# A change to a kernel

A Trainium2 kernel in raw Bass. Each change is traced through the code before it is run; then its result is given, and at the end why.

## The inputs

From the reference program:

~~~python
kernel_name = 'mk_vit_tower_cls_d1_tok_img1024_r4_c0a0ec'
~~~

The reference program's inputs, by name, type and shape:

~~~text
x: float32 [128, 3, 64, 64]
cls_tok: float32 [1, 1, 256]
L0_tok_W: float32 [256, 768]
L0_tok_b: float32 [256]
L0_tok_pos_emb: float32 [16, 256]
L0_attn_wq: float32 [256, 256]
L0_attn_wk_a: float32 [64, 256]
L0_attn_wk_b: float32 [256, 64]
L0_attn_wv_a: float32 [64, 256]
L0_attn_wv_b: float32 [256, 64]
L0_attn_wo: float32 [256, 256]
L0_ffn_Wq: float32 [256, 1024]
L0_ffn_bq: float32 [1024]
L0_ffn_Wk: float32 [256, 1024]
L0_ffn_bk: float32 [1024]
L0_ffn_Wv: float32 [256, 1024]
L0_ffn_bv: float32 [1024]
L0_ffn_Wr: float32 [256, 16]
L0_ffn_br: float32 [16]
L0_ffn_Wo: float32 [256, 256]
L0_ffn_bo: float32 [256]
~~~

## The kernel

This version passes the check below. Parts that the changes do not touch are left out, as marked.

~~~python
from contextlib import ExitStack
import concourse.bass as bass
from concourse import mybir
ALU = mybir.AluOpType
ACT = mybir.ActivationFunctionType
AX_X = mybir.AxisListType.X
F32 = mybir.dt.float32
F16 = mybir.dt.float16
I32 = mybir.dt.int32
P = 128
B = 128
D = 256
KT = D // P
NPATCH = 16
NTOK = NPATCH + 1
# ... lines 16 to 19 left out
NSLOT = 4
EPS = 1e-5
BANK = 512
QROW = 32
IPG = P // QROW
NGRP = B // IPG
CHUNKS = [[0]] + [[4 * c + 1 + i for i in range(4)] for c in range(NPATCH // 4)]
UG = 2
UI = UG * IPG
NU = NGRP // UG
HH = NH1 // 2
ROWH = HH * NTOK
TP = IPG
NTILE = (B * NSLOT + NE * (TP - 1)) // TP
GR = 7
GU = 2 * GR
PU = GU * TP
NV = NTILE // GU
NPAIR = NTILE * TP
assert NV * GU == NTILE
TCOL = TP * NTOK
# ... lines 41 to 47 left out
XS, WS = 16.0, 64.0
# ... lines 49 to 52 left out
for _name, _n in (("ident", P), ("own_head", HH), ("even", 1), ("odd", 1), ("eps", 1), ("eps_scaled", 1), ("cos", D), ("sin", D),
                  ("before", P), ("one", P), ("tri", NE * NE), ("tile_starts", B // TP), ("pair", NPAIR),
                  ("row", 1), ("slot", NSLOT * NE), ("br", NE)):
# ... lines 56 to 60 left out
def free(ap, *dims):
    return bass.AP(ap.tensor, ap.offset, [tuple(ap.ap[0])] + [tuple(d) for d in dims])
def flat(ap):
    return ap.rearrange("p a b -> p (a b)")
def build(nc, a, out, pair_rows):
    with ExitStack() as ctx:
        wsplit = nc.dram_tensor("wsplit", (NE, P, WHEAD), F16, kind="Internal").ap()
        def sb(name, cols, dt=F32):
            return ctx.enter_context(nc.sbuf_tensor(name, [P, cols], dt))
        def sem(name):
            return ctx.enter_context(nc.semaphore(name))
# ... lines 72 to 79 left out
        _bd_words = GU * TCOL
        bd_odd = r1[:, _bd:_bd + _bd_words].bitcast(F16).rearrange("p (x g n) -> p x g n", x=2, g=GU)
        _xg = KT * 2 * PU * QROW
# ... lines 83 to 86 left out
        og = r1[:, _og:_og + NSLOT * NTOK * HD2].rearrange("p (s n) -> p s n", s=NSLOT)
# ... lines 88 to 111 left out
        k2 = r3[:, _k2:_k2 + GU * TCOL].bitcast(F16).rearrange("p (u n) -> p u n", u=2)
        _k2l = _k2 + GU * TCOL
        k2l = r3[:, _k2l:_k2l + GU * TCOL].bitcast(F16).rearrange("p (u n) -> p u n", u=2)
        k2l32 = r3[:, _k2l:_k2l + GU * TCOL]
        _pT = _k2l + GU * TCOL
        p2Tx = r3[:, _pT:_pT + 2 * GU * QROW].bitcast(F16).rearrange("p (u x g q) -> p u x g q", u=2, x=2, g=GU)
# ... lines 118 to 125 left out
        bvT = sb("bvT", KT * NSLOT * NE)[:, :].rearrange("p (k e) -> p k e", k=KT)
        pick_row = sb("pick_row", NE)
        quad = sb("quad", IPG)
# ... lines 129 to 137 left out
        pairs_of = sb("pairs_of", NPAIR, F16)
# ... lines 139 to 158 left out
        xs = sb("xs", 2 * D)[:, :].rearrange("p (u d) -> p u d", u=2)
        mx = sb("mx", 2 * 32)[:, :].rearrange("p (u b) -> p u b", u=2)
        rs = sb("rs", 2 * 32)[:, :].rearrange("p (u b) -> p u b", u=2)
        rinv = sb("rinv", 2 * 32)[:, :].rearrange("p (u b) -> p u b", u=2)
        odd_part = sb("odd_part", 2 * 136)[:, :].rearrange("p (f n) -> p f n", f=2)
        msumT = sb("msumT", KT * P)[:, :].rearrange("p (k n) -> p k n", k=KT)
# ... lines 165 to 170 stand in the diff
            return ps[:, i * BANK + lo:i * BANK + hi]
        def const(name):
            lo, hi = CONSTS[name]
            return cst[:, lo:hi]
        ident = const("ident")
# ... lines 176 to 195 left out
        bd_ready = sem("bd_ready")
        bd_last = sem("bd_last")
# ... lines 198 to 251 left out
        route = sem("route")
        mask_ready = sem("mask_ready")
        ranks_done = sem("ranks_done")
        compared = sem("compared")
        head_col = sem("head_col")
        head_row = sem("head_row")
# ... lines 258 to 263 stand in the diff
        fill_act = sem("fill_act")
        fill_dve = sem("fill_dve")
        qk_done = sem("qk_done")
        q2_ready = sem("q2_ready")
        q2_low = sem("q2_low")
        k2_ready = sem("k2_ready")
        k2_low = sem("k2_low")
        k2_twice = sem("k2_twice")
        v2_low = sem("v2_low")
        pT_high = sem("pT_high")
        pT_low = sem("pT_low")
# ... lines 275 to 282 left out
        pv2_done = sem("pv2_done")
        o2_ready = sem("o2_ready")
        o2_stored = [sem(f"o2_stored{i}") for i in range(2)]
        og_ready = [sem(f"og_ready{s}") for s in range(NSLOT)]
        og2_dve = sem("og2_dve")
        og2_act = sem("og2_act")
        og_turned = sem("og_turned")
        ogT_high = sem("ogT_high")
        ogT_ready = sem("ogT_ready")
        wo2_high = sem("wo2_high")
        wo2_split = sem("wo2_split")
# ... lines 294 to 299 stand in the diff
        HALF_PROJ = NPROJ // 2
        SPREAD = TCOL // 16 * 16
        def rows_of(v, first, rows, lo=0, n=GU):
            return bass.AP(pair_rows.tensor, (v * PU + IPG * lo) * PITCH + first * HD2,
                           [(HD2, rows), (IPG * PITCH, n), (1, HD2)])
        def stores(i):
# ... lines 306 to 319 left out
        def bd_of(v):
            return bd_odd if v % 2 else bd_even
        def xg_of(v):
            return (xg_odd if v // 2 % 2 else xg_even)[:, :, PU * QROW * (v % 2):]
        def fill_bank(at):
            return at % 4 if at < NFILL else at % 2
        def turn_bank(k, i):
            return i % 2 if k else i
        def turned_heads(k, i, x):
            lo, n = P * BATCHES[i][0], P * len(BATCHES[i])
            return ogT1[:, i % 2, x, 0:n] if k else ogT0[:, x, lo:lo + n]
# ... lines 331 to 336 stand in the diff
        FILLS = []
        for u in range(0, NV, 2):
            FILLS += [(u, 2, (k,), first, 4) for k in range(2 * KT) for first in range(0, NTOK - 1, 4)]
            FILLS += [(u, 2, tuple(range(2 * KT)), NTOK - 1, 1)]
        ON_ACT = [at % 3 != 1 for at in range(NFILL)]
# ... lines 342 to 356 left out
        def fill_ends(at):
            u, units, ks, first, n = FILLS[at]
            if len(ks) > 1:
                return (free(xg_of(u)[:, 0, first:], (2 * PU * QROW, len(ks)), (QROW, PU * units)),
                        free(bank(fill_bank(at)), (PU * units, len(ks)), (1, PU * units)))
            return (free(xg_of(u)[:, ks[0], first:], (QROW, PU * units), (1, n)),
                    free(bank(fill_bank(at)), (1, PU * units), (PU * units, n)))
        block = ctx.enter_context(nc.Block())
        @block.sync
        def _(sp):
# ... lines 367 to 397 left out
            for s in range(NSLOT):
# ... lines 399 to 417 left out
            def weights_of(words, g):
                head = (words[g // PACKED] >> (HEAD_BITS * (g % PACKED))) % NE
                return split_rows[bass.ds(head * (P * WHEAD), P * WHEAD)].rearrange("(p n) -> p n", p=P)
# ... lines 421 to 426 left out
            def store_rows(v):
                sp.wait_ge(o2_ready, 2 * (v + 1))
                sp.dma_start(rows_of(v, 0, SPREAD), o2[0:SPREAD, v % 2]).then_inc(o2_stored[v % 2], 16)
                sp.dma_start(rows_of(v, SPREAD, TCOL - SPREAD), o2[SPREAD:TCOL, v % 2]).then_inc(o2_stored[v % 2], 16)
# ... lines 431 to 438 left out
            for lo in (0, GR):
                sp.wait_ge(o2_ready, 2 * (NV - 1) + lo // GR + 1)
                sp.dma_start(rows_of(NV - 1, 0, SPREAD, lo, GR), o2[0:SPREAD, (NV - 1) % 2, lo:lo + GR])\
                    .then_inc(o2_stored[(NV - 1) % 2], 16)
# ... lines 443 to 448 left out
        def _(pool):
# ... lines 450 to 458 left out
            def bias(n):
                pool.tensor_tensor(h[:, n, :], h[:, n, :], tokb[:, :], ALU.add).then_inc(hb_ready, 1)
            def rotate(w, i):
                pool.tensor_tensor(w[:, 0, :], w[:, 0, :], const("cos"), ALU.mult).then_inc(turning, 1)
                pool.tensor_tensor(w[:, 1, :], w[:, 1, :], const("sin"), ALU.mult).then_inc(turning, 1)
                pool.wait_ge(turning, 2 * i + 2)
                pool.tensor_tensor(w[:, 0, :], w[:, 0, :], w[:, 1, :], ALU.add).then_inc(rotated, 1)
# ... lines 466 to 477 left out
            def expand(u):
                if u >= 2:
                    pool.wait_ge(s_done, u - 1)
                pool.tensor_tensor(
                    free(kx[:, u % 2, 0, :], (ROWH, UI), (NTOK, HH), (1, NTOK)),
                    free(kr[:, 0, UI * NTOK * u:], (NTOK, UI), (0, HH), (1, NTOK)),
                    free(const("own_head"), (0, UI), (1, HH), (0, NTOK)), ALU.mult).then_inc(kx0_ready, 1)
            def normalise(u):
                pool.wait_ge(rinv_ready, u + 1)
                pool.tensor_tensor(p1[:, u % 2, :, 0:NTOK], p1[:, u % 2, :, 0:NTOK],
                                   free(rinv[:, u % 2, :], (1, 32), (0, NTOK)), ALU.mult).then_inc(norm_done, 1)
# ... lines 489 to 494 left out
            for u in range(NU):
                if u + 2 < NU:
# ... lines 497 to 504 left out
            def clear_gaps(u):
                pool.memset(free(xg_even[:, 0, PU * QROW * u + NTOK:], (2 * PU * QROW, 2 * KT), (QROW, PU), (1, 1)),
                            0.0).then_inc(xg_clear, 1)
                pool.memset(free(xg_even32[:, PU * QROW // 2 * u + NTOK // 2 + 1:], (PU * QROW, 2 * KT), (QROW // 2, PU),
                                 (1, QROW // 2 - NTOK // 2 - 1)), 0.0).then_inc(xg_clear, 1)
            def clear_odd_gaps(k):
                pool.memset(free(xg_odd[:, k, NTOK:], (QROW, 4 * PU), (1, 1)), 0.0).then_inc(xg_clear, 1)
                pool.memset(free(xg_odd32[:, PU * QROW * k + NTOK // 2 + 1:], (QROW // 2, 4 * PU),
                                 (1, QROW // 2 - NTOK // 2 - 1)), 0.0).then_inc(xg_clear, 1)
            gaps = (QROW, 2 * GU * IPG), (1, QROW - NTOK)
# ... lines 515 to 521 left out
            def add_bias(n):
                pool.tensor_tensor(h[:, n, :], h[:, n, :], bo[:, :], ALU.add).then_inc(hbo_ready, 1)
            def biased(v):
                return min(NTOK, max(0, 2 * (v - 1)))
            def keys_twice(v, r):
# ... lines 527 to 534 left out
                elif (v, r) == (NV - 1, 1):
                    pool.wait_ge(pT_high, NV - 1)
                elif r == 1:
                    pool.wait_ge(bd_ready, 4 * (v - 1) + 1)
                elif biased(v):
                    pool.wait_ge(hbo_ready, biased(v))
                else:
                    pool.wait_ge(bd_ready, 4 * (v - 1))
                lo, n = GR * TCOL * r, GR * TCOL
                pool.tensor_copy(k2[0:HD2, v % 2, lo:lo + n], k2[HD2:P, v % 2, lo:lo + n]).then_inc(k2_twice, 1)
            def split_high(v):
                pool.wait_ge(k2_twice, min(2 * v + 3, 2 * NV))
                pool.wait_ge(p2T_ready, v + 1)
                if v >= 2:
                    pool.wait_ge(bd_ready, 4 * (v - 1))
                pool.tensor_copy(free(p2Tx[:, v % 2, 0], (QROW, GU), (1, NTOK)),
                                 free(p2T[:, v % 2], (QROW, GU), (1, NTOK))).then_inc(pT_high, 1)
            def split_low(v):
                if v == NV - 2:
                    pool.wait_ge(k2_twice, 2 * NV)
                pool.wait_ge(pT_high, v + 1)
                pool.tensor_tensor(free(p2Tx[:, v % 2, 1], (QROW, GU), (1, NTOK)),
                                   free(p2T[:, v % 2], (QROW, GU), (1, NTOK)),
                                   free(p2Tx[:, v % 2, 0], (QROW, GU), (1, NTOK)), ALU.subtract).then_inc(pT_low, 1)
            def block_diagonal(v, r, x):
                pool.wait_ge(pT_low if x else pT_high, v + 1)
                if v >= 2:
                    pool.wait_ge(pv2_done, 2 * (v - 2) + r + 1)
# ... lines 563 to 568 stand in the diff
                if v >= 1:
# ... lines 570 to 575 stand in the diff
                    clear_odd_gaps(KT)
                if v >= 1:
                    pool.wait_ge(k2_twice, 2 * v + 2)
                    block_diagonal(v - 1, 0, 1)
                    block_diagonal(v - 1, 1, 0)
                    block_diagonal(v - 1, 1, 1)
                if v == 1:
                    pool.wait_ge(bo_ready, 1)
                for n in range(biased(v), biased(v + 1)):
                    add_bias(n)
                keys_twice(v + 1, 0)
            split_high(NV - 2)
            keys_twice(NV - 1, 1)
            split_low(NV - 2)
# ... lines 590 to 608 stand in the diff
                i = (turned_pairs(c - 1) if c else 0) + k
                act.wait_ge(xn_turned, i + 1)
                if c >= 2:
                    act.wait_ge(proj_in, 4 * (c - 2) + 2)
                    act.wait_ge(lat_in, c - 1)
                n = min(2, len(CHUNKS[c]) - 2 * k) * P
                nc.scalar.activation(free(xnT[:, c % 2, 0, 2 * P * k:], (512, KT), (1, n)),
                                     free(bank(2 + k), (256, KT), (1, n)), ACT.Copy).then_inc(xnT_ready, 1)
            def project_out(r):
                act.wait_ge(proj_in, r + 1)
                chunk = CHUNKS[r // 4]
                nc.scalar.activation(free((qr if r % 4 < 2 else kr)[:, r % 2, chunk[0]:], (1, len(chunk)), (NTOK, B)),
                                     free(bank(4 + r % 4), (P, len(chunk)), (1, P)), ACT.Copy).then_inc(proj_act, 1)
# ... lines 622 to 626 left out
            def latents_out(c):
                chunk = CHUNKS[c]
                act.wait_ge(lat_in, c + 1)
                for g in range(UG):
                    nc.scalar.activation(
                        free(lat[:, chunk[0] + P * g:], (1, len(chunk)), (QROW * UI, NU), (QROW, IPG)),
                        free(bank(2, g), (P, len(chunk)), (UI, NU), (UG, IPG)), ACT.Copy).then_inc(lat_ready, 1)
            def split_high(s):
                act.wait_ge(ld[f"w{s}"], 16)
                nc.scalar.activation(wring[:, NE // 2 * (s % 2):NE // 2 * (s % 2 + 1), s // 2, 0, :],
                                     wst[:, s, :].rearrange("p (e d) -> p e d", e=NE // 2), ACT.Copy, scale=WS)\
# ... lines 638 to 661 left out
            nc.scalar.activation(wb[:, :], braw[:, 0:P], ACT.Copy, scale=WS).then_inc(b_high, 1)
            project_out(4 * (len(CHUNKS) - 1) + 2)
            def v1_out(r):
                act.wait_ge(v_in, r + 1)
                nc.scalar.activation(free(v1[:, 2 * r, :], (1, BANK)), bank(4 + r % 4), ACT.Copy).then_inc(v_act, 1)
            def expand(u):
                if u >= 2:
                    act.wait_ge(s_done, u - 1)
                for e in range(HH):
                    lo = CONSTS["own_head"][0] + e
                    nc.scalar.activation(free(kx[:, u % 2, 1, e * NTOK:], (ROWH, UI), (1, NTOK)),
                                         free(kr[:, 1, UI * NTOK * u:], (NTOK, UI), (1, NTOK)), ACT.Copy,
                                         scale=cst[:, lo:lo + 1]).then_inc(kx1_ready, 1)
# ... lines 675 to 684 left out
            v1_out(10)
            def odd_heads(u):
                act.wait_ge(pv_done, IPG * (u + 1))
                if u >= 1:
                    act.wait_ge(oT_ready, 2 * u)
                nc.scalar.activation(free(odd_part[:, 0, :], (136, 2), (NTOK, UI), (1, NTOK)),
# ... lines 691 to 702 stand in the diff
                    v1_out(12)
                    v1_out(14)
            nc.scalar.activation(ident16[:, :], ident, ACT.Copy).then_inc(small, 1)
            for i in range(NTOK + 2):
                if i >= 2:
                    n = i - 2
# ... lines 709 to 711 left out
                    nc.scalar.activation(xs[:, n % 2, :], h[:, n, :], ACT.Identity, bias=shift[:, n:n + 1],
                                         scale=rstd[:, NTOK + n:NTOK + n + 1]).then_inc(xs_ready, 1)
                if i < NTOK:
                    at = NTOK + i
                    act.wait_ge(mv2_ready, i + 1)
                    nc.scalar.activation(sd[:, at:at + 1], mv[:, at, 1:2], ACT.Sqrt, bias=const("eps_scaled"),
                                         scale=XS ** -2).then_inc(sd2_ready, 1)
                if i >= 2:
                    act.wait_ge(xs_ready, n + 1)
                    nc.scalar.activation(xh[:, n, :], xs[:, n % 2, :], ACT.Copy).then_inc(xh_ready, 1)
# ... lines 722 to 726 left out
            nc.scalar.activation(bv_out, bank(5, 0, D)[0:HD2], ACT.Copy).then_inc(bv_out_ready, 1)
            act.wait_ge(wo1_done, NTOK)
            def fill_out(at):
# ... lines 730 to 735 left out
                nc.scalar.activation(dst, src, ACT.Copy).then_inc(fill_act, 1)
# ... lines 737 to 741 left out
            def q_out(v, r):
# ... lines 743 to 748 left out
                nc.scalar.activation(free(q2[0:HD2, v % 2, GR * r, :], (P, GR), (QROW, IPG), (1, NTOK)),
                                     free(bank(2 + r)[0:HD2], (TCOL, GR), (NTOK, IPG), (1, NTOK)), ACT.Copy,
                                     scale=1 / (XS * WS)).then_inc(q2_ready, 1)
            def k_high(v, r):
# ... lines 753 to 756 left out
                lo, n = GR * TCOL * r, GR * TCOL
                nc.scalar.activation(k2[HD2:P, v % 2, lo:lo + n], bank(2 + r, 0, n)[HD2:P], ACT.Copy,
                                     scale=1 / (XS * WS)).then_inc(k2_ready, 1)
            def v_out(v, r):
                act.wait_ge(v2_in, 2 * v + r + 1)
                if v >= 2:
                    act.wait_ge(pv2_done, 2 * (v - 2) + r + 1)
                    act.wait_ge(v2_low, 2 * (v - 2) + r + 1)
                nc.scalar.activation(v2[:, v % 2, 0, GR * r:GR * r + GR, 0:HD2], free(bank(4), (HD2, GR), (1, HD2)), ACT.Copy,
                                     scale=1 / (XS * WS)).then_inc(v2_ready, 1)
            def pick(v):
# ... lines 768 to 770 left out
                for j in range(IPG):
                    rows = slice(QROW * j, QROW * j + QROW)
                    nc.scalar.activation(free(p2[rows, v % 2, 0, :], (GR * QROW, 2), (QROW, GR), (1, NTOK)),
                                         free(bank(5, NTOK * j)[rows], (BANK, 2), (TCOL, GR), (1, NTOK)),
                                         ACT.Copy).then_inc(picked, 1)
            def store_rows(v):
                act.wait_ge(o2_ready, 2 * (v + 1))
                act.dma_start(rows_of(v, 0, SPREAD), o2[0:SPREAD, v % 2]).then_inc(o2_stored[v % 2], 16)
                act.dma_start(rows_of(v, SPREAD, TCOL - SPREAD), o2[SPREAD:TCOL, v % 2]).then_inc(o2_stored[v % 2], 16)
            def exponent(v):
                act.wait_ge(sub2_done, v + 1)
                nc.scalar.activation(p2[:, v % 2, :, 0:NTOK], p2[:, v % 2, :, 0:NTOK], ACT.Exp,
                                     scale=HD2 ** -0.5).then_inc(exp2_done, 1)
# ... lines 784 to 786 left out
            for v in range(NV - 1):
# ... lines 788 to 797 left out
                if v == 0:
                    act.wait_ge(slots_turned, 1)
                    nc.scalar.activation(slotsT, bank(7, 0, P)[0:HD2], ACT.Copy).then_inc(slotsT_ready, 1)
                v_out(v, 0)
# ... lines 802 to 805 left out
                fills_out(v, 7)
                v_out(v, 1)
            pick(NV - 2)
            k_high(NV - 1, 0)
            exponent(NV - 2)
            q_out(NV - 1, 0)
            k_high(NV - 1, 1)
            q_out(NV - 1, 1)
            v_out(NV - 1, 0)
            pick(NV - 1)
            exponent(NV - 1)
            v_out(NV - 1, 1)
            for x in range(2):
                act.wait_ge(pT_low if x else pT_high, NV)
                if x == 0:
                    act.wait_ge(pv2_done, 2 * (NV - 2))
                for i in range(IPG):
                    nc.scalar.activation(free(bd_of(NV - 1)[:, x, GR, NTOK * i:], (TCOL, GR), (1, NTOK)),
                                         free(p2Tx[:, (NV - 1) % 2, x, GR], (QROW, GR), (1, NTOK)), ACT.Copy,
                                         scale=quad[:, i:i + 1]).then_inc(bd_last, 1)
            act.wait_ge(ld["late"], LATE)
            nc.scalar.activation(free(wo2x[:, 0, 0, :], (1, KT * D)), free(wo2[:, 0, :], (1, KT * D)), ACT.Copy,
                                 scale=WS).then_inc(wo2_high, 1)
            for lo in (0, GR):
                act.wait_ge(o2_ready, 2 * (NV - 1) + lo // GR + 1)
                act.dma_start(rows_of(NV - 1, SPREAD, TCOL - SPREAD, lo, GR),
# ... lines 832 to 838 stand in the diff
                        .then_inc(og2_act, 1)
                for i, batch in enumerate(BATCHES):
                    e = len(BATCHES) * k + i
                    act.wait_ge(og_turned, e + 1)
                    if k == 1 and i >= 2:
                        act.wait_ge(wo2_done, BATCHES[i - 2][-1] + 1)
                    n = P * len(batch)
                    nc.scalar.activation(turned_heads(k, i, 0), bank(turn_bank(k, i), 0, n), ACT.Copy, scale=XS)\
                        .then_inc(ogT_high, 1)
        @block.vector
        def _(dve):
            dve.memset(ps[:, 0:4 * BANK], 0.0).then_inc(ps_clear, 1)
            def norm_stats(n):
                if n:
                    dve.wait_ge(embedded, n)
                    dve.wait_ge(hb_ready, n)
                    dve.tensor_tensor(h[:, n, :], bank((n - 1) % 2, 0, D), h[:, n, :], ALU.add).then_inc(h_ready, 1)
# ... lines 856 to 859 left out
            def norm_out(n):
# ... lines 861 to 866 left out
                dve.tensor_scalar(xn[:, n % 8, :], h[:, n, :], mv[:, n, 0:1], rstd[:, n:n + 1],
                                  ALU.subtract, ALU.mult).then_inc(xn_ready, 1)
# ... lines 869 to 880 left out
            def split_low(s):
                dve.wait_ge(w_high, s + 1)
                own = slice(NE // 2 * (s % 2), NE // 2 * (s % 2 + 1))
                dve.scalar_tensor_tensor(out=wring[:, own, s // 2, 1, :],
                                         in0=wst[:, s, :].rearrange("p (e d) -> p e d", e=NE // 2), scalar=WS,
                                         in1=wring[:, own, s // 2, 0, :], op0=ALU.mult, op1=ALU.subtract)\
# ... lines 887 to 912 left out
            dve.scalar_tensor_tensor(out=wb[low_rows, :], in0=braw[low_rows, 0:P], scalar=WS, in1=wb[low_rows, :],
                                     op0=ALU.mult, op1=ALU.subtract).then_inc(b_split, 1)
            def v_out(r):
                dve.wait_ge(v_in, r + 1)
                dve.tensor_copy(free(v1[:, 2 * r, :], (1, BANK)), bank(4 + r % 4)).then_inc(v_dve, 1)
            dve.wait_ge(w_low, 4)
            for r in range(1, 8, 2):
                v_out(r)
            def scores(u):
                return free(bank(2 * (u % 2)), (BANK, 2), (NTOK, 16), (1, NTOK))
            def soft_in(u):
                dve.wait_ge(s_done, u + 1)
                dve.tensor_reduce(mx[:, u % 2, :], scores(u), AX_X, ALU.max).then_inc(mx_ready, 1)
                dve.wait_ge(mx_ready, u + 1)
                if u >= 2:
                    dve.wait_ge(p1T_ready, u - 1)
                dve.tensor_tensor(free(p1[:, u % 2], (512, 2), (32, 16), (1, NTOK)), scores(u),
                                  free(mx[:, u % 2, :], (16, 2), (1, 16), (0, NTOK)),
                                  ALU.subtract).then_inc(sub_done, 1)
            dve.wait_ge(v_in, NGRP // 4)
            for i in range(NU + 3):
                if 2 <= i < NU + 2:
                    u = i - 2
                    dve.wait_ge(norm_done, u + 1)
                    if u >= 2:
# ... lines 938 to 943 stand in the diff
                    dve.tensor_reduce(rs[:, u % 2, :], p1[:, u % 2, :, 0:NTOK], AX_X, ALU.add).then_inc(rs_ready, 1)
                    dve.wait_ge(rs_ready, u + 1)
# ... lines 946 to 956 stand in the diff
                    dve.wait_ge(v_in, NGRP // 2)
                if i >= 3:
                    u = i - 3
                    dve.wait_ge(odd_ready, u + 1)
                    for f in range(2):
                        dve.scalar_tensor_tensor(
# ... lines 963 to 966 left out
                            op0=ALU.mult, op1=ALU.add).then_inc(oT_ready, 1)
            dve.wait_ge(ld["cst_rest"], 16)
            dve.tensor_tensor(pick_row[:, :], ident[:, 0:NE], ident[:, QROW:QROW + NE], ALU.add).then_inc(made, 1)
            dve.tensor_reduce(quad[:, :], ident.rearrange("p (j n) -> p j n", j=IPG), AX_X, ALU.add).then_inc(made, 1)
            dve.scalar_tensor_tensor(out=head_part[:, :], in0=ident[:, 0:NE], scalar=1 / XS,
                                     in1=const("pair")[:, 0:NE], op0=ALU.mult, op1=ALU.mult).then_inc(made, 1)
            def residual(n):
                dve.wait_ge(wo1_done, n + 1)
                dve.tensor_tensor(h[:, n, :], bank(n % 4, 0, D), h[:, n, :], ALU.add).then_inc(h2_ready, 1)
# ... lines 976 to 981 left out
            def scale(n):
                dve.wait_ge(sd2_ready, n + 1)
                dve.reciprocal(rstd[:, NTOK + n:NTOK + n + 1], sd[:, NTOK + n:NTOK + n + 1]).then_inc(rstd2_ready, 1)
            def shift_of(n):
                dve.wait_ge(rstd2_ready, n + 1)
                dve.scalar_tensor_tensor(out=shift[:, n:n + 1], in0=mv[:, NTOK + n, 0:1], scalar=-1.0,
                                         in1=rstd[:, NTOK + n:NTOK + n + 1], op0=ALU.mult, op1=ALU.mult)\
                    .then_inc(shift_ready, 1)
            for n in range(NTOK + 2):
                if n < NTOK:
                    residual(n)
                if n >= 2:
                    scale(n - 2)
# ... lines 995 to 1001 left out
            dve.tensor_reduce(sd[:, 0:1], head_part[:, :], AX_X, ALU.add).then_inc(made, 1)
            dve.wait_ge(made, 4)
            dve.wait_ge(bits_placed, PACKED + 2)
            dve.tensor_scalar(head16[:, :], bit_place[:, :], sd[:, 0:1], None, ALU.mult).then_inc(made, 1)
# ... lines 1006 to 1013 left out
            over, inv, overs, at_slot = rt[:, 176:192], rt[:, 192:193], rt[:, 193:194], rt[:, 196:200]
# ... lines 1015 to 1017 left out
            hot = rt[:, 832:832 + NPAIR]
            placed = rt[:, 832 + NPAIR:832 + NPAIR + NSLOT * NE]
# ... lines 1020 to 1023 left out
            step(dve.scalar_tensor_tensor(out=logits, in0=bank(6, 0, NE), scalar=1 / (NTOK * XS),
                                          in1=const("br"), op0=ALU.mult, op1=ALU.add))
# ... lines 1026 to 1028 left out
            step(dve.tensor_scalar(dist, ex, inv, None, ALU.mult))
            step(dve.max(top[:, :], dist))
            fourth = top[:, NSLOT - 1:NSLOT]
# ... lines 1032 to 1034 left out
            step(dve.tensor_reduce(overs, over, AX_X, ALU.add))
            dve.wait_ge(compared, 2)
            step(dve.tensor_tensor_scan(taken, zeros[:, :], level, overs, ALU.add, ALU.add))
            step(dve.scalar_tensor_tensor(out=taken, in0=taken, scalar=float(NSLOT), in1=level,
                                          op0=ALU.is_le, op1=ALU.mult))
            dve.tensor_tensor(chosen, over, taken, ALU.add).then_inc(mask_ready, 1)
            dve.wait_ge(mask_ready, 1)
            step(dve.tensor_tensor_scan(taken, zeros[:, :], chosen, 0.0, ALU.add, ALU.add))
            step(dve.tensor_tensor(slot, taken, chosen, ALU.subtract))
            dve.wait_ge(ranks_done, 1)
            step(dve.tensor_scalar(count, bank(7, 0, NE), (TP - 1) / 2, QUADS, ALU.add, ALU.add))
            step(dve.tensor_tensor_scan(end, minus_quads[:, :], count, 0.0, ALU.add, ALU.add))
            step(dve.scalar_tensor_tensor(out=base, in0=end, scalar=QUADS, in1=count, op0=ALU.add, op1=ALU.subtract))
            both = ((NE, 2), (1, NE))
            step(dve.tensor_tensor(free(sq1, *both), free(base, *both), free(pick_row[:, :], (0, 2), (1, NE)), ALU.mult))
            step(dve.tensor_reduce(span, free(sq1, *both), AX_X, ALU.add))
            tile_pair = free(const("pair"), (TP, NTILE))
            step(dve.tensor_scalar(sq2[:, 0:NTILE], tile_pair, span[:, 0:1], XS, ALU.is_ge, ALU.mult))
            dve.scalar_tensor_tensor(out=tile_head[:, :], in0=tile_pair, scalar=span[:, 1:2],
                                     in1=sq2[:, 0:NTILE], op0=ALU.is_lt, op1=ALU.mult).then_inc(head_col, 1)
            dve.wait_ge(ranks_done, 2)
            step(dve.tensor_tensor(place, base, in_head, ALU.add))
            step(dve.tensor_tensor(place, place, chosen, ALU.mult))
            dve.wait_ge(head_row, 1)
            dve.tensor_copy(heads[0:1, :], bank(7, 64, 64 + WORDS * NV)[0:1]).then_inc(heads_ready, 1)
            by_slot = ((NE, NSLOT), (1, NE))
            step(dve.tensor_tensor(free(sl, *by_slot), free(slot, (0, NSLOT), (1, NE)),
                                   free(const("slot"), *by_slot), ALU.is_equal))
            step(dve.tensor_tensor(free(placed, *by_slot), free(sl, *by_slot), free(place, (0, NSLOT), (1, NE)),
                                   ALU.mult))
            step(dve.tensor_reduce(at_slot, free(placed, *by_slot), AX_X, ALU.add))
            dve.tensor_copy(idx[:, :], at_slot).then_inc(idx_ready, 1)
            def one_hot(lo, hi):
                for s in range(NSLOT):
                    if s == 0:
                        step(dve.tensor_scalar(hot[:, lo:hi], const("pair")[:, lo:hi], at_slot[:, 0:1], None,
                                               ALU.is_equal))
                    else:
                        last = s == NSLOT - 1
                        ins = dve.scalar_tensor_tensor(
                            out=pairs_of[:, lo:hi] if last else hot[:, lo:hi], in0=const("pair")[:, lo:hi],
                            scalar=at_slot[:, s:s + 1], in1=hot[:, lo:hi], op0=ALU.is_equal, op1=ALU.add)
                        if last:
# ... lines 1078 to 1080 left out
            one_hot(0, 2 * PU)
# ... lines 1082 to 1094 left out
            def q_low(v, r):
# ... lines 1096 to 1100 left out
                rows = ((P, GR), (QROW, IPG), (1, NTOK))
                dve.scalar_tensor_tensor(
                    out=free(q2[HD2:P, v % 2, GR * r, :], *rows),
                    in0=free(bank(2 + r)[0:HD2], (TCOL, GR), (NTOK, IPG), (1, NTOK)), scalar=1 / (XS * WS),
                    in1=free(q2[0:HD2, v % 2, GR * r, :], *rows), op0=ALU.mult, op1=ALU.subtract).then_inc(q2_low, 1)
            def k_low(v, r):
# ... lines 1107 to 1111 left out
                lo, n = GR * TCOL * r, GR * TCOL
                dve.scalar_tensor_tensor(
                    out=k2l[0:HD2, v % 2, lo:lo + n], in0=bank(2 + r, 0, n)[HD2:P], scalar=1 / (XS * WS),
                    in1=k2[HD2:P, v % 2, lo:lo + n], op0=ALU.mult, op1=ALU.subtract).then_inc(k2_low, 1)
            def v_low(v, r):
                dve.wait_ge(v2_ready, 2 * v + r + 1)
                if v >= 2:
                    dve.wait_ge(pv2_done, 2 * (v - 2) + r + 1)
                dve.scalar_tensor_tensor(
                    out=v2[:, v % 2, 1, GR * r:GR * r + GR, 0:HD2], in0=free(bank(4), (HD2, GR), (1, HD2)),
                    scalar=1 / (XS * WS), in1=v2[:, v % 2, 0, GR * r:GR * r + GR, 0:HD2],
                    op0=ALU.mult, op1=ALU.subtract).then_inc(v2_low, 1)
            def soft_in(v):
                dve.wait_ge(picked, IPG * (v + 1))
                dve.tensor_reduce(mx[:, v % 2, 0:GU], p2[:, v % 2, :, 0:NTOK], AX_X, ALU.max).then_inc(mx2_ready, 1)
                dve.wait_ge(mx2_ready, v + 1)
                dve.tensor_tensor(p2[:, v % 2, :, 0:NTOK], p2[:, v % 2, :, 0:NTOK],
                                  free(mx[:, v % 2, :], (1, GU), (0, NTOK)), ALU.subtract).then_inc(sub2_done, 1)
            def turn(v):
# ... lines 1131 to 1133 left out
                if v >= 2:
                    dve.wait_ge(pT_low, v - 1)
                dve.transpose(free(p2T[:, v % 2], (1, GU * QROW)), free(p2[:, v % 2], (1, GU * QROW)))\
                    .then_inc(p2T_ready, 1)
            def head_out(v, r):
                at = 2 * v + r
                dve.wait_ge(pv2_done, at + 1)
                if v >= 2:
                    dve.wait_ge(o2_stored[v % 2], v // 2 * 32)
                dve.reciprocal(rinv[0:TCOL, r, 0:GR], free(bank(weigh_bank(v, r), HD2)[0:TCOL], (VCOL, GR)))\
                    .then_inc(rinv2_ready, 1)
                dve.wait_ge(rinv2_ready, at + 1)
                dve.tensor_tensor(o2[0:TCOL, v % 2, GR * r:GR * r + GR, :],
                                  free(bank(weigh_bank(v, r))[0:TCOL], (VCOL, GR), (1, HD2)),
                                  free(rinv[0:TCOL, r, :], (1, GR), (0, HD2)), ALU.mult).then_inc(o2_ready, 1)
            for at in range(NFILL):
                if not ON_ACT[at]:
                    fill_out(at)
# ... lines 1152 to 1161 stand in the diff
                k_low(v, 0)
                if v >= 1:
                    turn(v - 1)
                if v == 1:
                    dve.wait_ge(bv_done, 1)
                    dve.wait_ge(ld["late"], LATE)
                    dve.tensor_tensor(bo[:, :], bank(7, 0, D), bo[:, :], ALU.add).then_inc(bo_ready, 1)
# ... lines 1169 to 1178 left out
            soft_in(NV - 2)
# ... lines 1180 to 1182 left out
            k_low(NV - 1, 1)
            q_low(NV - 1, 1)
            head_out(NV - 3, 0)
            v_low(NV - 1, 0)
            head_out(NV - 3, 1)
            soft_in(NV - 1)
            turn(NV - 1)
            head_out(NV - 2, 0)
            v_low(NV - 1, 1)
            head_out(NV - 2, 1)
            head_out(NV - 1, 0)
            head_out(NV - 1, 1)
            dve.wait_ge(wo2_high, 1)
            dve.scalar_tensor_tensor(out=free(wo2x[:, 1, 0, :], (1, KT * D)), in0=free(wo2[:, 0, :], (1, KT * D)),
# ... lines 1197 to 1203 stand in the diff
            def low_heads(k, i):
                e = len(BATCHES) * k + i
                dve.wait_ge(ogT_high, e + 1)
                dve.scalar_tensor_tensor(out=turned_heads(k, i, 1), in0=bank(turn_bank(k, i), 0, P * len(BATCHES[i])),
                                         scalar=XS, in1=turned_heads(k, i, 0), op0=ALU.mult, op1=ALU.subtract)\
                    .then_inc(ogT_ready, 1)
# ... lines 1210 to 1216 left out
            for i, batch in enumerate(BATCHES):
                if i + 1 < len(BATCHES):
                    low_heads(1, i + 1)
                for n in batch:
                    dve.wait_ge(wo2_done, n + 1)
                    dve.wait_ge(hbo_ready, n + 1)
                    dve.scalar_tensor_tensor(out=h[:, n, :], in0=bank(2 + n % WO_BANKS, 0, D), scalar=1 / (XS * WS),
                                             in1=h[:, n, :], op0=ALU.mult, op1=ALU.add).then_inc(y_ready, 1)
        @block.tensor
        def _(pe):
# ... lines 1227 to 1274 left out
            def keep_awake(times):
                for i in range(times):
                    pe.matmul(bank(3), ident16[:, :], free(ident16[:, :], (0, 4), (1, P)), start=True, stop=True)
# ... lines 1278 to 1295 left out
            def scores(u):
# ... lines 1297 to 1300 left out
                for f in range(2):
                    for i in range(UI):
                        j, at = QROW * (i % IPG), i // IPG * ROWH
                        img = UI * u + UG * (i % IPG) + i // IPG
# ... lines 1305 to 1308 left out
            def weigh(u):
# ... lines 1310 to 1312 left out
                for turn, j in enumerate((0, 2, 1, 3)):
                    rows = slice(QROW * j, QROW * j + NTOK)
                    if turn >= 2:
                        pe.wait_ge(pv_done, IPG * u + turn - 1)
                    for g in range(UG):
                        for f in range(2):
                            at = 2 * P * (j % 2) + P * g + 2 * NTOK * f
                            for c in range(4):
                                b = 16 * f + HH * g + 2 * c
                                lo = P * f + QROW * c
                                mm = pe.matmul(bank(4 + 2 * (u % 2) + j // 2, at, at + 2 * NTOK)[QROW * c:QROW * c + QROW],
                                               v1[rows, UG * u + g, lo:lo + QROW],
                                               p1T[rows, u % 2, b:b + 2, 0:NTOK], start=True, stop=True)
# ... lines 1326 to 1344 left out
            for u in range(NU):
                if u + 2 < NU:
# ... lines 1347 to 1349 left out
            pe.wait_ge(oT_ready, 2 * NU)
# ... lines 1351 to 1383 left out
            keep_awake(0)
# ... lines 1385 to 1391 left out
            def gather_fill(at):
# ... lines 1393 to 1401 left out
                cols = PU * units
                for i, (k, n) in enumerate((k, first + n) for k in ks for n in range(tokens)):
                    x = (xh, xl)[k // KT]
                    lo = P * (k % KT)
                    mm = pe.matmul(bank(fill_bank(at), cols * i, cols * i + cols), x[:, n, lo:lo + P],
                                   pairs_of[:, PU * u:PU * u + cols], start=True, stop=True)
# ... lines 1408 to 1415 left out
            def qk(v, r):
# ... lines 1417 to 1420 left out
                pe.matmul(bank(2 + r, 0, GR * TCOL), wb[:, :], free(tile_head[:, GR * at:], (1, GR), (0, TCOL)),
                          start=True, stop=False)
                for i in range(GR):
# ... lines 1424 to 1426 left out
                    dst = bank(2 + r, TCOL * i, TCOL * i + TCOL)
# ... lines 1428 to 1446 left out
            def scores2(v, r):
# ... lines 1448 to 1452 left out
                if v >= 1:
                    pe.wait_ge(picked, IPG * v)
                for i in range(GR):
                    g = GR * r + i
                    dst = bank(5 + r, TCOL * i, TCOL * i + TCOL)
                    pe.matmul(dst, q2[:, v % 2, g, :], k2[:, v % 2, TCOL * g:TCOL * g + TCOL], start=True, stop=False)
                    mm = pe.matmul(dst, q2[:, v % 2, g, :], k2l[:, v % 2, TCOL * g:TCOL * g + TCOL],
                                   start=False, stop=True)
                mm.then_inc(s2_done, 1)
            def weigh2(v, r):
                last = (v, r) == (NV - 1, 1)
                if last:
                    pe.wait_ge(bd_last, 2 * IPG)
                else:
                    pe.wait_ge(bd_ready, 4 * v + 2 * r + 2)
                if v < 2:
                    pe.wait_ge(ones_set, 2)
                pe.wait_ge(v2_low, 2 * v + r + 1)
                if 2 * v + r >= 1 and not last:
                    pe.wait_ge(o2_ready, 2 * v + r)
                for i in range(GR):
                    g = GR * r + i
                    for m, (b, x) in enumerate(((0, 0), (0, 1), (1, 0))):
                        mm = pe.matmul(bank(weigh_bank(v, r), VCOL * i, VCOL * i + HD2 + 1)[0:TCOL], bd_of(v)[:, b, g, :],
                                       v2[:, v % 2, x, g, 0:HD2 + 1], start=m == 0, stop=m == 2)
                mm.then_inc(pv2_done, 1)
            keep_awake(0)
# ... lines 1480 to 1523 left out
            keep_awake(9)
# ... lines 1525 to 1527 left out
            def turn_heads(k, i):
                e = len(BATCHES) * k + i
                pe.wait_ge(og2_dve, 2 * (k + 1) - (i == 0))
                pe.wait_ge(og2_act, 2 * (k + 1) - (i == 0))
                if k == 1:
                    pe.wait_ge(ogT_ready, i + 1 if i < 2 else e - 1)
                for at, n in enumerate(BATCHES[i]):
                    mm = pe.transpose(bank(turn_bank(k, i), P * at, P * at + P), og2[:, n, P * k:P * k + P], ident)
# ... lines 1536 to 1542 stand in the diff
            turn_heads(1, 0)
            for i, batch in enumerate(BATCHES):
                if i + 1 < len(BATCHES):
                    turn_heads(1, i + 1)
                pe.wait_ge(ogT_ready, len(BATCHES) + i + 1)
                for at, n in enumerate(batch):
# ... lines 1549 to 1555 left out
def constants(np, br):
# ... lines 1557 to 1566 left out
    put("pair", np.arange(NPAIR)[None, :])
# ... lines 1568 to 1576 left out
    put("slot", np.repeat(np.arange(NSLOT), NE)[None, :])
# ... lines 1578 to 1581 left out
def kernel(**inputs):
# ... lines 1583 to 1589 left out
    rows = np.concatenate([np.arange(D), np.arange(D) ^ 1])
    image = i["x"].reshape(B, 3, 4, 16, 4, 16).transpose(2, 1, 3, 5, 4, 0).reshape(4, PKT, P, 512)
    wk = np.zeros((P, 2 * D), np.float32)
    wk[:64] = i["L0_attn_wk_b"][rows].T
# ... lines 1594 to 1596 left out
    w = np.concatenate(heads, axis=3)
    w = w.reshape(KT, P, 2, NE // 2 * 192).transpose(0, 2, 1, 3).reshape(4, P, NE // 2 * 192)
    bias = np.concatenate([i[f"L0_ffn_b{n}"].reshape(NE, HD2) for n in "qkv"], axis=1)
    wb = np.zeros((2, P, NE // 2 * 192), np.float32)
    wb[:, 0] = wb[:, QROW] = bias.reshape(2, NE // 2 * 192)
    arrays = {
# ... lines 1603 to 1608 left out
        "wq": tiled(i["L0_attn_wq"][rows].T).reshape(P, KT, 2, D),
# ... lines 1610 to 1622 left out
    pair_rows = nc.dram_tensor("pair_rows", (NPAIR, NTOK * HD2), F32, kind="Internal").ap()
    build(nc, aps, out, pair_rows)
    r = run_bass_kernel_spmd(nc, [{f"in_{n}": v for n, v in arrays.items()}], core_ids=[0])
    return r.results[0]["out"]
~~~

## The check

Each version is built for the chip and then run in the instruction-level simulator with its race detector on. The run must end, and the outputs must be finite and agree with the reference within bounds. A version can fail by a data race, a semaphore race, a deadlock, NaN or inf, wrong values, a read of memory that it has not written, or a refusal by the build. The simulator fills memory that was never written with NaN and refuses most reads of bytes that still belong to an earlier tile.

## Change 1, to the kernel above

~~~diff
--- before.py
+++ after.py
@@ -165,6 +165,8 @@
         rt = r2[:, 2048:3584]
         warm = sb("warm", 1)
         idx = sb("idx", NSLOT, I32)
+        idx_late = sb("idx_late", NSLOT, I32)
+        aside = sb("aside", NSLOT)
         heads = sb("heads", WORDS * NV, I32)
         ps = ctx.enter_context(nc.psum_tensor("ps", [P, 8 * BANK], F32))
         def bank(i, lo=0, hi=BANK):
@@ -258,6 +260,7 @@
         heads_ready = sem("heads_ready")
         pairs_ready = sem("pairs_ready")
         idx_ready = sem("idx_ready")
+        set_aside = sem("set_aside")
         hbo_ready = sem("hbo_ready")
         xg_clear = sem("xg_clear")
         fill_done = sem("fill_done")
@@ -294,6 +297,8 @@
         wo2_done = sem("wo2_done")
         y_ready = sem("y_ready")
         stored = sem("stored")
+        def gathered_rows(s):
+            return 32 if s in EARLY else 16
         def turned_pairs(c):
             return sum(-(-len(x) // 2) for x in CHUNKS[:c + 1])
         NPROJ = 4 * len(CHUNKS)
@@ -331,6 +336,9 @@
         BATCHES = [list(range(n, min(n + 4, NTOK))) for n in range(0, NTOK, 4)]
         WO_BANKS = 6
         OG_FIRST = 4
+        EARLY = {0: NV - 5, 2: NV - 5, 1: NV - 3}
+        LATE_ORDER = (0, 1, 3, 2)
+        NOWHERE = 4096
         NFILL = 17
         SLOT_ON_ACT = (True, False, True, False, True, False, True, True)
         EXTRA = 1
@@ -563,6 +571,14 @@
                 pool.tensor_tensor(free(bd_of(v)[:, x, GR * r, :], (TCOL, GR), (NTOK, IPG), (1, NTOK)),
                                    free(p2Tx[:, v % 2, x, GR * r], (QROW, GR), (0, IPG), (1, NTOK)),
                                    free(quad[:, :], (0, GR), (1, IPG), (0, NTOK)), ALU.mult).then_inc(bd_ready, 1)
+            def gather_early(s):
+                for i in range(2):
+                    pool.wait_ge(o2_stored[i], 32 * len(range(i, EARLY[s], 2)))
+                pool.wait_ge(idx_ready, 2)
+                rows = PU * EARLY[s]
+                pool.indirect_dma_start(og[:, s, :], None, pair_rows[0:rows],
+                                        bass.IndirectOffsetOnAxis(ap=idx[:, s:s + 1], axis=0),
+                                        bounds_check=rows - 1, oob_is_err=False).then_inc(og_ready[s], 16)
             pool.wait_ge(made, 2)
             keys_twice(0, 0)
             for v in range(NV - 1):
@@ -570,6 +586,9 @@
                     split_high(v - 1)
                     split_low(v - 1)
                     block_diagonal(v - 1, 0, 0)
+                if v == NV - 2:
+                    gather_early(0)
+                    gather_early(2)
                 keys_twice(v, 1)
                 if v == 0:
                     clear_odd_gaps(0)
@@ -590,19 +609,26 @@
             for r in range(2):
                 for x in range(2):
                     block_diagonal(NV - 2, r, x)
+            gather_early(1)
             split_high(NV - 1)
             split_low(NV - 1)
             for x in range(2):
                 block_diagonal(NV - 1, 0, x)
             for n in range(biased(NV - 1), NTOK):
                 add_bias(n)
+            for s in EARLY:
+                pool.wait_ge(og_ready[s], 16)
             for i in range(2):
                 pool.wait_ge(o2_stored[i], stores(i))
-            pool.wait_ge(idx_ready, 1)
-            for s in range(NSLOT):
-                pool.indirect_dma_start(og[:, s, :], None, pair_rows,
-                                        bass.IndirectOffsetOnAxis(ap=idx[:, s:s + 1], axis=0))\
-                    .then_inc(og_ready[s], 16)
+            for s in LATE_ORDER:
+                if s in EARLY:
+                    pool.indirect_dma_start(og[:, s, :], None, pair_rows,
+                                            bass.IndirectOffsetOnAxis(ap=idx_late[:, s:s + 1], axis=0),
+                                            bounds_check=NPAIR - 1, oob_is_err=False).then_inc(og_ready[s], 16)
+                else:
+                    pool.indirect_dma_start(og[:, s, :], None, pair_rows,
+                                            bass.IndirectOffsetOnAxis(ap=idx[:, s:s + 1], axis=0))\
+                        .then_inc(og_ready[s], 16)
         @block.scalar
         def _(act):
             def turned(c, k):
@@ -691,12 +717,12 @@
                                      free(bank(4 + 2 * (u % 2), NTOK), (2 * NTOK, 2), (P, UI), (1, NTOK)),
                                      ACT.Copy, scale=const("odd")).then_inc(odd_ready, 1)
             for i in range(NU + 3):
-                if i >= 3:
-                    odd_heads(i - 3)
                 if i < NU:
                     act.wait_ge(sub_done, i + 1)
                     nc.scalar.activation(p1[:, i % 2, :, 0:NTOK], p1[:, i % 2, :, 0:NTOK], ACT.Exp,
                                          scale=HD1 ** -0.5).then_inc(exp_done, 1)
+                if i >= 3:
+                    odd_heads(i - 3)
                 if i + 2 < NU:
                     expand(i + 2)
                 if i == 0:
@@ -832,7 +858,7 @@
                               o2[SPREAD:TCOL, (NV - 1) % 2, lo:lo + GR]).then_inc(o2_stored[(NV - 1) % 2], 16)
             for k in range(KT):
                 s = 2 * k + 1
-                act.wait_ge(og_ready[s], 16)
+                act.wait_ge(og_ready[s], gathered_rows(s))
                 for lo, hi in ((0, OG_FIRST), (OG_FIRST, NTOK)):
                     nc.scalar.activation(free(og2[:, lo, HD2 * s:], (D, hi - lo), (1, HD2)),
                                          free(og[:, s, HD2 * lo:], (HD2, hi - lo), (1, HD2)), ACT.Copy)\
@@ -938,6 +964,11 @@
                         dve.wait_ge(pv_done, IPG * (u - 1))
                     dve.transpose(free(p1T[:, u % 2], (1, 1024)), free(p1[:, u % 2], (1, 1024)))\
                         .then_inc(p1T_ready, 1)
+                if i < NU:
+                    soft_in(i)
+                if i == 0:
+                    v_out(9)
+                    v_out(11)
                 if 1 <= i < NU + 1:
                     u = i - 1
                     dve.wait_ge(exp_done, u + 1)
@@ -946,11 +977,6 @@
                     if u >= 2:
                         dve.wait_ge(norm_done, u - 1)
                     dve.reciprocal(rinv[:, u % 2, :], rs[:, u % 2, :]).then_inc(rinv_ready, 1)
-                if i < NU:
-                    soft_in(i)
-                if i == 0:
-                    v_out(9)
-                    v_out(11)
                 if i == 1:
                     v_out(13)
                     v_out(15)
@@ -1152,10 +1178,18 @@
             dve.tensor_tensor(free(sl, *by_slot), free(sl, *by_slot), free(chosen, (0, NSLOT), (1, NE)),
                               ALU.mult).then_inc(slots_ready, 1)
             one_hot(2 * PU, 4 * PU)
+            def late_rows():
+                for s in EARLY:
+                    dve.tensor_scalar(aside[:, s:s + 1], at_slot[:, s:s + 1], float(PU * EARLY[s]), float(NOWHERE),
+                                      ALU.is_lt, ALU.mult).then_inc(set_aside, 1)
+                dve.wait_ge(set_aside, len(EARLY))
+                dve.tensor_tensor(idx_late[:, 0:len(EARLY)], at_slot[:, 0:len(EARLY)], aside[:, 0:len(EARLY)], ALU.add)\
+                    .then_inc(idx_ready, 1)
             for v in range(NV - 1):
                 fills_out(v, 0, 1)
                 if v == 0:
                     one_hot(4 * PU, NPAIR)
+                    late_rows()
                 if v >= 1:
                     soft_in(v - 1)
                 fills_out(v, 2, 3)
@@ -1197,7 +1231,7 @@
                                      scalar=WS, in1=free(wo2x[:, 0, 0, :], (1, KT * D)), op0=ALU.mult,
                                      op1=ALU.subtract).then_inc(wo2_split, 1)
             def lay_out(s):
-                dve.wait_ge(og_ready[s], 16)
+                dve.wait_ge(og_ready[s], gathered_rows(s))
                 for lo, hi in ((0, OG_FIRST), (OG_FIRST, NTOK)):
                     dve.tensor_copy(free(og2[:, lo, HD2 * s:], (D, hi - lo), (1, HD2)),
                                     free(og[:, s, HD2 * lo:], (HD2, hi - lo), (1, HD2))).then_inc(og2_dve, 1)
@@ -1536,7 +1570,7 @@
                 mm.then_inc(og_turned, 1)
             for i in range(2):
                 pe.wait_ge(o2_stored[i], stores(i))
-            keep_awake(24)
+            keep_awake(12)
             pe.wait_ge(wo2_split, 1)
             for i in range(len(BATCHES)):
                 turn_heads(0, i)
~~~

### Trace

1. The diff, hunk by hunk.
- New SBUF tensors `idx_late` (I32, 4 columns) and `aside` (F32, 4 columns); new semaphore `set_aside`.
- `gathered_rows(s)`: 32 for slots in `EARLY`, else 16. `EARLY = {0: NV-5, 2: NV-5, 1: NV-3}`, `LATE_ORDER`, `NOWHERE = 4096`.
- Pool: `gather_early(s)` gathers `pair_rows[0:rows]` into `og[:, s, :]`. It runs for slots 0 and 2 at v = NV-2, and for slot 1 after the NV-2 block diagonals. The final gathers of the slots in `EARLY` use `idx_late`.
- ACT: `odd_heads(i-3)` moves behind the Exp of unit i.
- ACT and DVE readers of `og` wait for `gathered_rows(s)`.
- DVE: `soft_in(i)`, `v_out(9)` and `v_out(11)` move ahead of the `rs`/`rinv` block.
- DVE: `late_rows()` at v = 0. PE: `keep_awake(24)` becomes 12.

2. Numbers. `rt` has 1536 columns and must hold 832 + NPAIR + 4·NE. With NE = 16 (`over` has 16 columns), NTILE = (512+48)/4 = 140, NV = 10, PU = 56 and NPAIR = 560; 832+560+64 = 1456 fits. EARLY is {0:5, 2:5, 1:7}, so `rows` is 280, 280 and 392. The two new tensors are 16 bytes each per partition.

3. Index split. `aside[:, s]` is 4096 where `at_slot < PU*EARLY[s]`, else 0. The keys of EARLY are 0, 2, 1, which cover `aside[:, 0:3]`, and the add waits `set_aside >= 3`. A row of slot 0 with index 100 is in bounds early (bound 279); its late index 4196 exceeds 559 and is skipped. Index 300 is skipped early and gathered late. Index 280 fails `is_lt` and goes late. Each partition is fetched once. Column 3 of `idx_late` is unwritten, and slot 3 reads `idx`. An fp32 value into an I32 output is exact below 2^24. Pool waits `idx_ready >= 2` in `gather_early`, and all later gathers follow that wait.

4. Are early rows landed? Each unit before the last posts two DMAs of 16 on `o2_stored[v % 2]`. For EARLY = 5 the waits are 96 (units 0, 2, 4) and 64 (units 1, 3); for 7 they are 128 and 96. These cover rows 0–279 and 0–391. Can a later store fill the count? Unit 6 raises `o2_stored[0]` past 96, but `head_out(6)` first waits `o2_stored[0] >= 6//2*32 = 96`. Unit 5 likewise waits 64 and unit 8 waits 128, so each value is a full count reached before later stores issue.

5. Can the pool's new waits hang? At v = 8 the pool has issued every `block_diagonal` of unit 6 and (7,0,0) before waiting on unit 4's store. The first `head_out` after the DVE loop is `head_out(NV-3, 0)` = unit 7, so unit 6 ends in loop trip 8 and unit 4 in trip 6. Its needs, `bd_ready` to 20, are long issued. `gather_early(1)` needs unit 6 stored. DVE trip 8 needs pool work no later than `keys_twice(9, ·)`, all issued before that call. The positions of `store_rows` in the SP and ACT loops are left out; ACT's trip 8 depends on nothing the pool issues after `gather_early(1)` among the printed lines.

6. `og_ready`. The pool waits `og_ready[s] >= 16` for the early slots before the late gather, so the two writes to `og[:, s]` are ordered, and 16 can only come from the early DMA. Readers wait 32, or 16 for slot 3. The Trainium skill, "DMA: Bandwidth & Descriptors", states that only the full count shows landed data; 32 is the full count of both DMAs.

7. Who else holds `og`'s bytes during the early write? `og` is carved from `r1`, which also holds `bd_odd` and apparently `xg_odd`. The offsets `_bd` and `_og` are left out. `og` takes 4·17·64 = 4352 words, 1088 per slot. `xg_even` takes KT·2·PU·QROW·2 fp16 = 7168 words, and `bd_odd` takes 952. `bd_odd` is live for units 7 and 9, after the early gathers. By `xg_of`, units 8 and 9 (v//2 = 4) use `xg_even`, and units 6 and 7 use `xg_odd`. At pool trip 8, `keys_twice(8,0)` has passed, so `qk(8,0)` has run; `xg_even` is live, and `xg_odd` was last read by PE for unit 7. The pool has passed `p2T_ready >= 8` and `pT_low >= 8`, which follow `scores2(7)`, but the value projection of unit 7 is ordered to the pool only through unseen waits. With the offsets unseen, an overlap can be neither shown nor excluded. This is the open risk.

8. Does the early gather read unwritten DRAM? Its source is `pair_rows[0:rows]`, fully stored by step 4, padding pairs included, since `store_rows` writes all GU tiles. Skipped partitions of `og` stay stale until the late gather, and no reader runs before 32.

9. DVE reorder, with NU = 16. Trip i now runs transpose(i-2), `soft_in(i)`, reduce and reciprocal(i-1), then the oT step(i-3). `soft_in(i)` writes `p1[:, i % 2]` after `p1T_ready >= i-1`, posted by transpose(i-2) just before; that line closes the overwrite. It waits `s_done >= i+1`. PE issues scores two units ahead. Scores(i) needs `expand(i)`, issued in ACT trip i-2, and bank 2(i%2) released by sub(i-2) in DVE trip i-2. On the pool, normalise(i-2) precedes transpose(i-2) already. Could pool `expand(i)` sit behind normalise(i-1), which now needs a later reciprocal? The pool loop tests `u + 2 < NU`, so `expand(i)` belongs to trip i-2, whose normalise is of unit i-2 at most. No cycle forms. `rs` and `rinv` keep their waits on `exp_done`, `rs_ready` and `norm_done >= u-1`. `v_out(9)` and `v_out(11)` stay in trip 0, ahead of the trip-1 pair, so the `v_dve` order is unchanged.

10. ACT reorder. Trip i waits `sub_done >= i+1`, from DVE trip i, which previously finished oT(i-4) in trip i-1; that needed `odd_heads(i-4)` from ACT trip i-1, already issued. `odd_heads(i-3)` then waits `pv_done >= 4(i-2)` and `oT_ready >= 2(i-3)`, both satisfiable. DVE's transpose(i-2) waits `pv_done >= 4(i-3)`, which is weigh(i-4). Weigh(i-3) needs its banks freed by oT(i-5), finished earlier. Trip 3: Exp(3), `odd_heads(0)`, then DVE oT(0). Trip 18: no Exp, `odd_heads(15)`. Exp touches `p1`; `odd_heads` touches `odd_part` and banks 4–7, so the neighbours share no bytes.

11. Bank overlap after the reorder: `soft_in` reads banks 0–3 while ACT reads 4–7. DVE's oT step waits `odd_ready` before its own read. `keep_awake` writes bank 3 and posts no semaphore; its count alters timing only.

12. Weighing. No printed line yields a certain fault. The index split is exact, the semaphore counts are whole, and both reordered loops close without a cycle. The riskiest new access is the early gather into `og` in `r1` while other views of `r1` are live; its source side is closed by `pool.wait_ge(o2_stored[i], 32 * len(range(i, EARLY[s], 2)))` and its second write by `pool.wait_ge(og_ready[s], 16)`. The destination aliasing rests on unseen offsets and would show as a data race. The forecast is a pass, with that race as the leading alternative.

Verdict before the run: it passes the check (chance of passing: 66 in 100).

### Result

The version failed with a data race.

~~~text
RaceCondition: Serialization hazard (Pool instruction with Q7 core 4 reading SBUF partitions 64-79 then Pool instruction with Q7 core 0 reading SBUF partitions 64-79): the earlier instruction completes at semaphore $238 >= 16 and engine Pool has only waited for $238 >= 0 when the current instruction issues; two Q7 cores both reading, or both writing, the same 16 SBUF partitions at the same time can corrupt data and hang the Pool engine (seen on trn2 hardware). Make the Pool engine wait for the earlier instruction's completion before it issues the current one.
Earlier instruction:
I-1787 :  PL DMACopy out=[dt.float32@r1_set+5304:[[12544, 128], [1, 1088]]] in=[dt.float32@pair_rows_set:[[1088, 280], [1, 1088]], dt.int32@idx_set:[[4, 128], [1, 1]], R[Pool_val_279_1785]] queue=qPoolDynamic mode=Copy oob_is_err=False cce_op=AluOpType.bypass single_packet=False ant_dge_precooked=False  update:S[og_ready0]+=16
Current instruction:
I-1797 :  PL TensorCopy wait:S[bd_ready]>=29 out=[dt.float16@r3_set+18396:[[25600, 64], [1, 476]]] in=[dt.float16@r3_set+1656796:[[25600, 64], [1, 476]]]  update:S[k2_twice]++1
~~~

## Trying a fix

The earlier instruction is `gather_early(0)`: its DMA raises `og_ready0`, and Q7 core 4 reads `idx` on partitions 64-79. The current one, raising `k2_twice`, is `keys_twice(v, 1)`: its source `k2[HD2:P]` starts at partition 64, and cores count from there, so core 0 reads 64-79. Pool has waited for 0 of the gather's 16. The new calls at `v == NV - 2` set this off; `gather_early(2)` has the same slip, and two more `keys_twice` calls follow. The repair must keep unfinished gathers away from these copies. After `keys_twice(NV - 1, 1)`, `split_low(NV - 2)` waits for `k2_twice` at `2 * NV`, so every copy is complete. Beside `gather_early(1)`, all gathers need no extra completion wait, and the later Pool compute lines printed start at partition 0.

~~~diff
--- before.py
+++ after.py
@@ -587,7 +587,4 @@
                     split_low(v - 1)
                     block_diagonal(v - 1, 0, 0)
-                if v == NV - 2:
-                    gather_early(0)
-                    gather_early(2)
                 keys_twice(v, 1)
                 if v == 0:
@@ -610,5 +607,6 @@
                 for x in range(2):
                     block_diagonal(NV - 2, r, x)
-            gather_early(1)
+            for s in EARLY:
+                gather_early(s)
             split_high(NV - 1)
             split_low(NV - 1)
~~~

All three early gathers now follow the last half-partition copy and its completion wait, so the reported pairing is gone in both directions. Their row limits and completion counts are unchanged, and slot 1's existing storage waits already exceed those of slots 0 and 2, so no new cycle appears. The later start also gives older users of `r1` more time. The unseen layout of `r1` and a fault hidden behind the first stop remain the risks; a pass is likely. Chance of passing: 82 in 100.

The patched version passed the check.

The passing run confirms that the reported pairing is gone; it was not run on a chip, and it does not show that `og` was free at the old place. The patch cures the fault. It gives up the starts of slots 0 and 2 in trip `NV - 2`, ahead of the last copies. Waiting for `og_ready[0]` and `og_ready[2]` at 16 before `keys_twice(v, 1)` would likely also do, untested.

## Why change 1 failed

The Trainium skill, "GPSIMD Engine Reference", states that consecutive Pool instructions are no barrier between Q7 cores. The message adds that two cores both reading, or both writing, the same 16 partitions need a completion wait between them. Before the change every gather came last on Pool, and from trip 1 on each printed wait of `keys_twice` covered the Pool instruction just before it: `bd_ready`, `hbo_ready` or `pT_high`.

On a chip. The message reports corruption and Pool hangs on trn2 hardware (not run here).

The trace in hindsight. No step examined the Pool neighbour of the inserted gathers. Step 5 treated trip 8 only as a hang question, and step 10 checked neighbours for ACT alone. Step 12 then claimed "No printed line yields a certain fault" and put the risk on `og` aliasing, as if only shared bytes could conflict. The clue was the wait `bd_ready >= 4 * (v - 1) + 1`: the copy touches no `bd` bytes, so that wait serves the preceding Pool instruction, and it skips both gathers.

Step 7's aliasing risk was not reported. The patched version still writes `og` ahead of the final stores, but slots 0 and 2 later than the change did, so its pass does not settle the trip-8 position. Step 7 also names a wait that Pool has not made there: before the trip-8 gathers it has waited for `pT_high >= 8` in `block_diagonal(7, 0, 0)`, not for `pT_low >= 8`. Its placing of unit 7's use of `bd_odd` after the early gathers leaves out that `block_diagonal(7, 0, 0)`, which writes `bd_odd`, is issued just before them in trip 8.

Step 5's order claim about `gather_early(1)` holds, since both `keys_twice(9, ·)` calls issue before it. Step 2's 560 pairs and step 4's counts (96/64, 128/96) recount correctly.

To carry over. When a Pool instruction, an indirect DMA included, is inserted among Pool instructions whose operands start at other partitions, check whether different Q7 cores would touch the same 16 partitions. Where two would both read, or both write, them, Pool must wait for the earlier instruction's completion before it issues the later one; a wait aimed at the former predecessor need not cover the inserted one.
